# First-layer attention schedule: the value-output weight products are moved into the start-up order

A Trainium2 kernel in raw Bass, reviewed for correctness before it was run.

## The reference

~~~python
import numpy as np
import jax
import jax.numpy as jnp
def _softmax(x, axis=-1):
    return jax.nn.softmax(x, axis=axis)
def _gelu(x):
    return jax.nn.gelu(x, approximate=True)
def _silu(x):
    return jax.nn.silu(x)
def _sigmoid(x):
    return jax.nn.sigmoid(x)
def _layernorm(x, axis=-1, eps=1e-05):
    m = jnp.mean(x, axis=axis, keepdims=True)
    v = jnp.var(x, axis=axis, keepdims=True)
    return (x - m) / jnp.sqrt(v + eps)
def _scatter_add(tgt, idx, src, axis=0):
    return tgt.at[idx].add(src)
def _segment_sum(src, seg, n):
    return jax.ops.segment_sum(src, seg, n)
kernel_name = 'mk_flamingo_gated_d2_seqx_r8_1b9f37'
def setup_inputs(seed: int=0):
    np.random.seed(seed)
    _w = jnp.asarray
    def _rec_inputs():
        import jax
        import jax.numpy as jnp
        _rk = jax.random.key(seed)
        x = -0.0003929 + 0.9999 * jax.random.normal(jax.random.fold_in(_rk, 1), (16, 128, 256), jnp.float32)
        _lenS = 128 - jax.random.randint(jax.random.fold_in(_rk, 7), (16,), 0, max(1, 128 // 4) + 1, jnp.int32)
        _lenS2 = 128 - jax.random.randint(jax.random.fold_in(_rk, 8), (16,), 0, max(1, 128 // 4) + 1, jnp.int32)
        _ctx_1024P = jax.random.normal(jax.random.fold_in(_rk, 11), (16, 16, 128), jnp.float32)
        _ctx_1024c = jax.random.dirichlet(jax.random.fold_in(_rk, 511), 0.3 * jnp.ones((16,), jnp.float32), (16, 128))
        _ctx_1024t = jnp.einsum('bsk,bkd->bsd', _ctx_1024c, _ctx_1024P)
        _ctx_1024t = _ctx_1024t * jax.lax.rsqrt(jnp.mean(jnp.square(_ctx_1024t)) + 1e-12) * 0.953939
        ctx_1024 = 0.000227908 + 0.99994 * (_ctx_1024t + 0.3 * jax.random.normal(jax.random.fold_in(_rk, 611), (16, 128, 128), jnp.float32))
        _validS = jnp.arange(128)[None, :] < _lenS[:, None]
        _validS2 = jnp.arange(128)[None, :] < _lenS2[:, None]
        _causal = jnp.tril(jnp.ones((128, 128), dtype=bool))
        mask_BxS2_bf1 = jnp.ones((16, 128), dtype=bool)
        _g = jax.random.normal(jax.random.fold_in(_rk, 9001), (2, 2), jnp.float32)
        _g = jnp.sign(_g) * jnp.maximum(jnp.abs(_g), 1.0) + (_g == 0) * 1.0
        g_xattn = _g[0]
        g_ffn = _g[1]
        return (x, ctx_1024, mask_BxS2_bf1, g_xattn, g_ffn)
    x, ctx_1024, mask_BxS2_bf1, g_xattn, g_ffn = _rec_inputs()
    def _L0_xattn_setup():
        import jax, jax.numpy as jnp
        import numpy as np
        EPS = 1e-05
        def rmsnorm(x, g, eps=EPS):
            var = jnp.mean(jnp.square(x), axis=-1, keepdims=True)
            return x * jax.lax.rsqrt(var + eps) * g
        key = jax.random.key(seed)
        ks = jax.random.split(key, 8)
        B, Sq, Skv = (2, 512, 64)
        dim, cdim, H, D = (256, 128, 16, 128)
        inner = H * D
        s = lambda f: 1.0 / np.sqrt(f)
        return {'hidden_states': jax.random.normal(ks[0], (B, Sq, dim), jnp.float32), 'encoder_hidden_states': jax.random.normal(ks[1], (B, Skv, cdim), jnp.float32), 'Wq': jax.random.normal(ks[2], (dim, inner), jnp.float32) * s(dim), 'Wk': jax.random.normal(ks[3], (cdim, inner), jnp.float32) * s(cdim), 'Wv': jax.random.normal(ks[4], (cdim, inner), jnp.float32) * s(cdim), 'Wo': jax.random.normal(ks[5], (inner, dim), jnp.float32) * s(inner), 'gq': jnp.ones((D,), jnp.float32), 'gk': jnp.ones((D,), jnp.float32)}
    _L0_xattn_all = _L0_xattn_setup()
    _L0_xattn_in = {k: v for k, v in _L0_xattn_all.items() if k in ('Wq', 'Wk', 'Wv', 'Wo', 'gq', 'gk')}
    del _L0_xattn_all
    def _L0_ffn_setup():
        import jax, jax.numpy as jnp
        import numpy as np
        BLOCK_SIZE = 32
        HIDDEN_SIZE = 256
        MLP_DIM = 2048
        NVFP4_LUT = jnp.array([0.0, 0.5, 1.0, 1.5, 2.0, 3.0, 4.0, 6.0, 0.0, -0.5, -1.0, -1.5, -2.0, -3.0, -4.0, -6.0], dtype=jnp.float32)
        def dequant_nvfp4(W_packed, scales, block=BLOCK_SIZE):
            N = W_packed.shape[0]
            low = W_packed & 15
            high = W_packed >> 4 & 15
            idx = jnp.stack([low, high], axis=-1).reshape(N, -1)
            vals = NVFP4_LUT[idx]
            K = vals.shape[1]
            vals = vals.reshape(N, K // block, block) * scales[:, :, None]
            return vals.reshape(N, K)
        key = jax.random.key(seed)
        ks = jax.random.split(key, 7)
        x = jax.random.normal(ks[0], (4, 32, HIDDEN_SIZE), dtype=jnp.float32)
        gate_W_packed = jax.random.randint(ks[1], (MLP_DIM, HIDDEN_SIZE // 2), 0, 32, dtype=jnp.int32)
        gate_scales = jax.random.uniform(ks[2], (MLP_DIM, HIDDEN_SIZE // BLOCK_SIZE), dtype=jnp.float32) * 0.1 + 0.001
        up_W_packed = jax.random.randint(ks[3], (MLP_DIM, HIDDEN_SIZE // 2), 0, 32, dtype=jnp.int32)
        up_scales = jax.random.uniform(ks[4], (MLP_DIM, HIDDEN_SIZE // BLOCK_SIZE), dtype=jnp.float32) * 0.1 + 0.001
        down_W_packed = jax.random.randint(ks[5], (HIDDEN_SIZE, MLP_DIM // 2), 0, 32, dtype=jnp.int32)
        down_scales = jax.random.uniform(ks[6], (HIDDEN_SIZE, MLP_DIM // BLOCK_SIZE), dtype=jnp.float32) * 0.1 + 0.001
        return {'x': x, 'gate_W_packed': gate_W_packed, 'gate_scales': gate_scales, 'up_W_packed': up_W_packed, 'up_scales': up_scales, 'down_W_packed': down_W_packed, 'down_scales': down_scales}
    _L0_ffn_all = _L0_ffn_setup()
    _L0_ffn_in = {k: v for k, v in _L0_ffn_all.items() if k in ('gate_W_packed', 'gate_scales', 'up_W_packed', 'up_scales', 'down_W_packed', 'down_scales')}
    del _L0_ffn_all
    def _L1_xattn_setup():
        import jax, jax.numpy as jnp
        import numpy as np
        N_HEADS = 16
        N_KV_HEADS = 8
        HEAD_DIM = 128
        D_TEXT = 256
        D_VISION = 128
        GROUPS = N_HEADS // N_KV_HEADS
        key = jax.random.key(seed)
        ks = jax.random.split(key, 6)
        B, T_text, T_vis = (4, 256, 72)
        text_hidden = jax.random.normal(ks[0], (B, T_text, D_TEXT), dtype=jnp.float32)
        vision_tokens = jax.random.normal(ks[1], (B, T_vis, D_VISION), dtype=jnp.float32)
        vision_mask = jnp.ones((B, T_vis), dtype=bool)
        s = 0.02
        Wq = jax.random.normal(ks[2], (D_TEXT, N_HEADS * HEAD_DIM), dtype=jnp.float32) * s
        Wk = jax.random.normal(ks[3], (D_VISION, N_KV_HEADS * HEAD_DIM), dtype=jnp.float32) * s
        Wv = jax.random.normal(ks[4], (D_VISION, N_KV_HEADS * HEAD_DIM), dtype=jnp.float32) * s
        Wo = jax.random.normal(ks[5], (N_HEADS * HEAD_DIM, D_TEXT), dtype=jnp.float32) * s
        return {'text_hidden': text_hidden, 'vision_tokens': vision_tokens, 'vision_mask': vision_mask, 'Wq': Wq, 'Wk': Wk, 'Wv': Wv, 'Wo': Wo}
    _L1_xattn_all = _L1_xattn_setup()
    _L1_xattn_in = {k: v for k, v in _L1_xattn_all.items() if k in ('Wq', 'Wk', 'Wv', 'Wo')}
    del _L1_xattn_all
    def _L1_ffn_setup():
        import jax, jax.numpy as jnp
        import numpy as np
        H = 256
        I_MOE = 176
        I_SH = 704
        E = 8
        TOP_K = 2
        B, S = (1, 256)
        def _silu_and_mul(gu, inter):
            return jax.nn.silu(gu[..., :inter]) * gu[..., inter:]
        key = jax.random.key(seed)
        ks = jax.random.split(key, 7)
        sc = 0.02
        return {'hidden_states': jax.random.normal(ks[0], (B, S, H), jnp.float32), 'W_router': jax.random.normal(ks[1], (E, H), jnp.float32) * sc, 'W_sgate': jax.random.normal(ks[2], (1, H), jnp.float32) * sc, 'Ws_gate_up': jax.random.normal(ks[3], (H, 2 * I_SH), jnp.float32) * sc, 'Ws_down': jax.random.normal(ks[4], (I_SH, H), jnp.float32) * sc, 'We_gate_up': jax.random.normal(ks[5], (E, H, 2 * I_MOE), jnp.float32) * sc, 'We_down': jax.random.normal(ks[6], (E, I_MOE, H), jnp.float32) * sc}
    _L1_ffn_all = _L1_ffn_setup()
    _L1_ffn_in = {k: v for k, v in _L1_ffn_all.items() if k in ('W_router', 'W_sgate', 'Ws_gate_up', 'Ws_down', 'We_gate_up', 'We_down')}
    del _L1_ffn_all
    return {'x': x, 'ctx_1024': ctx_1024, 'mask_BxS2_bf1': mask_BxS2_bf1, 'g_xattn': g_xattn, 'g_ffn': g_ffn, 'L0_xattn_Wq': _L0_xattn_in['Wq'], 'L0_xattn_Wk': _L0_xattn_in['Wk'], 'L0_xattn_Wv': _L0_xattn_in['Wv'], 'L0_xattn_Wo': _L0_xattn_in['Wo'], 'L0_xattn_gq': _L0_xattn_in['gq'], 'L0_xattn_gk': _L0_xattn_in['gk'], 'L0_ffn_gate_W_packed': _L0_ffn_in['gate_W_packed'], 'L0_ffn_gate_scales': _L0_ffn_in['gate_scales'], 'L0_ffn_up_W_packed': _L0_ffn_in['up_W_packed'], 'L0_ffn_up_scales': _L0_ffn_in['up_scales'], 'L0_ffn_down_W_packed': _L0_ffn_in['down_W_packed'], 'L0_ffn_down_scales': _L0_ffn_in['down_scales'], 'L1_xattn_Wq': _L1_xattn_in['Wq'], 'L1_xattn_Wk': _L1_xattn_in['Wk'], 'L1_xattn_Wv': _L1_xattn_in['Wv'], 'L1_xattn_Wo': _L1_xattn_in['Wo'], 'L1_ffn_W_router': _L1_ffn_in['W_router'], 'L1_ffn_W_sgate': _L1_ffn_in['W_sgate'], 'L1_ffn_Ws_gate_up': _L1_ffn_in['Ws_gate_up'], 'L1_ffn_Ws_down': _L1_ffn_in['Ws_down'], 'L1_ffn_We_gate_up': _L1_ffn_in['We_gate_up'], 'L1_ffn_We_down': _L1_ffn_in['We_down']}
def reference(x, ctx_1024, mask_BxS2_bf1, g_xattn, g_ffn, L0_xattn_Wq, L0_xattn_Wk, L0_xattn_Wv, L0_xattn_Wo, L0_xattn_gq, L0_xattn_gk, L0_ffn_gate_W_packed, L0_ffn_gate_scales, L0_ffn_up_W_packed, L0_ffn_up_scales, L0_ffn_down_W_packed, L0_ffn_down_scales, L1_xattn_Wq, L1_xattn_Wk, L1_xattn_Wv, L1_xattn_Wo, L1_ffn_W_router, L1_ffn_W_sgate, L1_ffn_Ws_gate_up, L1_ffn_Ws_down, L1_ffn_We_gate_up, L1_ffn_We_down):
    import jax
    import jax.numpy as jnp
    def _L0_xattn_ref(hidden_states, encoder_hidden_states, Wq, Wk, Wv, Wo, gq, gk):
        import jax, jax.numpy as jnp
        import numpy as np
        EPS = 1e-05
        def rmsnorm(x, g, eps=EPS):
            var = jnp.mean(jnp.square(x), axis=-1, keepdims=True)
            return x * jax.lax.rsqrt(var + eps) * g
        B, Sq, _ = hidden_states.shape
        Skv = encoder_hidden_states.shape[1]
        D = gq.shape[0]
        H = Wq.shape[1] // D
        scale = 1.0 / np.sqrt(D)
        q = (hidden_states @ Wq).reshape(B, Sq, H, D)
        k = (encoder_hidden_states @ Wk).reshape(B, Skv, H, D)
        v = (encoder_hidden_states @ Wv).reshape(B, Skv, H, D)
        q = rmsnorm(q, gq)
        k = rmsnorm(k, gk)
        scores = jnp.einsum('bqhd,bkhd->bhqk', q, k) * scale
        attn = jax.nn.softmax(scores, axis=-1)
        out = jnp.einsum('bhqk,bkhd->bqhd', attn, v)
        out = out.reshape(B, Sq, H * D)
        return out @ Wo
    def _L0_ffn_ref(x, gate_W_packed, gate_scales, up_W_packed, up_scales, down_W_packed, down_scales):
        import jax, jax.numpy as jnp
        import numpy as np
        BLOCK_SIZE = 32
        HIDDEN_SIZE = 256
        MLP_DIM = 2048
        NVFP4_LUT = jnp.array([0.0, 0.5, 1.0, 1.5, 2.0, 3.0, 4.0, 6.0, 0.0, -0.5, -1.0, -1.5, -2.0, -3.0, -4.0, -6.0], dtype=jnp.float32)
        def dequant_nvfp4(W_packed, scales, block=BLOCK_SIZE):
            N = W_packed.shape[0]
            low = W_packed & 15
            high = W_packed >> 4 & 15
            idx = jnp.stack([low, high], axis=-1).reshape(N, -1)
            vals = NVFP4_LUT[idx]
            K = vals.shape[1]
            vals = vals.reshape(N, K // block, block) * scales[:, :, None]
            return vals.reshape(N, K)
        B, S, H = x.shape
        xt = x.reshape(B * S, H)
        Wg = dequant_nvfp4(gate_W_packed, gate_scales)
        Wu = dequant_nvfp4(up_W_packed, up_scales)
        Wd = dequant_nvfp4(down_W_packed, down_scales)
        gate = jnp.einsum('th,nh->tn', xt, Wg)
        up = jnp.einsum('th,nh->tn', xt, Wu)
        gelu = jnp.tanh(0.7978845608028654 * (gate + 0.044715 * gate ** 3)) * gate * 0.5 + gate * 0.5
        inter = gelu * up
        out = jnp.einsum('tn,hn->th', inter, Wd)
        return out.reshape(B, S, H)
    def _L1_xattn_ref(text_hidden, vision_tokens, vision_mask, Wq, Wk, Wv, Wo):
        import jax, jax.numpy as jnp
        import numpy as np
        N_HEADS = 16
        N_KV_HEADS = 8
        HEAD_DIM = 128
        D_TEXT = 256
        D_VISION = 128
        GROUPS = N_HEADS // N_KV_HEADS
        B, T_text, _ = text_hidden.shape
        T_vis = vision_tokens.shape[1]
        scale = jnp.float32(np.sqrt(HEAD_DIM))
        q = (text_hidden @ Wq).reshape(B, T_text, N_HEADS, HEAD_DIM).transpose(0, 2, 1, 3)
        k = (vision_tokens @ Wk).reshape(B, T_vis, N_KV_HEADS, HEAD_DIM).transpose(0, 2, 1, 3)
        v = (vision_tokens @ Wv).reshape(B, T_vis, N_KV_HEADS, HEAD_DIM).transpose(0, 2, 1, 3)
        k = jnp.repeat(k, GROUPS, axis=1)
        v = jnp.repeat(v, GROUPS, axis=1)
        scores = jnp.einsum('bhtd,bhsd->bhts', q, k) / scale
        mask = vision_mask[:, None, None, :]
        scores = jnp.where(mask, scores, -jnp.inf)
        attn = jax.nn.softmax(scores, axis=-1)
        attn = jnp.nan_to_num(attn, nan=0.0)
        out = jnp.einsum('bhts,bhsd->bhtd', attn, v)
        out = out.transpose(0, 2, 1, 3).reshape(B, T_text, N_HEADS * HEAD_DIM)
        return out @ Wo
    def _L1_ffn_ref(hidden_states, W_router, W_sgate, Ws_gate_up, Ws_down, We_gate_up, We_down):
        import jax, jax.numpy as jnp
        import numpy as np
        H = 256
        I_MOE = 176
        I_SH = 704
        E = 8
        TOP_K = 2
        B, S = (1, 256)
        def _silu_and_mul(gu, inter):
            return jax.nn.silu(gu[..., :inter]) * gu[..., inter:]
        orig_shape = hidden_states.shape
        x = hidden_states.reshape(-1, H)
        T = x.shape[0]
        logits = x @ W_router.T
        probs = jax.nn.softmax(logits.astype(jnp.float32), axis=-1)
        rw, sel = jax.lax.top_k(probs, TOP_K)
        rw = rw.astype(x.dtype)
        combine = jnp.zeros((T, E), x.dtype).at[jnp.arange(T)[:, None], sel].add(rw)
        sh = _silu_and_mul(x @ Ws_gate_up, I_SH) @ Ws_down
        shared_out = sh * jax.nn.sigmoid(x @ W_sgate.T)
        gu = jnp.einsum('th,ehi->eti', x, We_gate_up)
        h = _silu_and_mul(gu, I_MOE)
        eo = jnp.einsum('eti,eih->eth', h, We_down)
        sparse_out = jnp.einsum('eth,te->th', eo, combine)
        return (shared_out + sparse_out).reshape(orig_shape)
    x = x + jnp.tanh(g_xattn[0]) * _L0_xattn_ref(_layernorm(x, axis=-1), ctx_1024, L0_xattn_Wq, L0_xattn_Wk, L0_xattn_Wv, L0_xattn_Wo, L0_xattn_gq, L0_xattn_gk)
    x = x + jnp.tanh(g_ffn[0]) * _L0_ffn_ref(_layernorm(x, axis=-1), L0_ffn_gate_W_packed, L0_ffn_gate_scales, L0_ffn_up_W_packed, L0_ffn_up_scales, L0_ffn_down_W_packed, L0_ffn_down_scales)
    x = x + jnp.tanh(g_xattn[1]) * _L1_xattn_ref(_layernorm(x, axis=-1), ctx_1024, mask_BxS2_bf1, L1_xattn_Wq, L1_xattn_Wk, L1_xattn_Wv, L1_xattn_Wo)
    x = x + jnp.tanh(g_ffn[1]) * _L1_ffn_ref(_layernorm(x, axis=-1), L1_ffn_W_router, L1_ffn_W_sgate, L1_ffn_Ws_gate_up, L1_ffn_Ws_down, L1_ffn_We_gate_up, L1_ffn_We_down)
    return x
_drawn_inputs = setup_inputs
def setup_inputs(seed=0):
    import zlib
    import numpy as np
    out = dict(_drawn_inputs(seed))
    spreads = {'g_ffn': (-1.0, 0.6), 'L0_xattn_gq': (1.0, 0.2), 'L0_xattn_gk': (1.0, 0.2)}
    factors = {'L1_xattn_Wq': 8.0,
     'L1_xattn_Wk': 8.0,
     'L1_xattn_Wv': 6.415,
     'L1_xattn_Wo': 6.33,
     'L1_ffn_W_router': 8.0,
     'L1_ffn_W_sgate': 8.0,
     'L1_ffn_Ws_gate_up': 8.0,
     'L1_ffn_Ws_down': 8.0,
     'L1_ffn_We_gate_up': 8.0,
     'L1_ffn_We_down': 8.0}
    for name, (base, spread) in spreads.items():
        noise = np.random.default_rng([zlib.crc32(name.encode()), seed]).standard_normal(out[name].shape)
        drawn = base * np.exp(spread * noise) if base else spread * noise
        out[name] = jnp.asarray(drawn.astype(out[name].dtype))
    for name, factor in factors.items():
        out[name] = (out[name] * factor).astype(out[name].dtype)
    return out
~~~

## The kernel before

This version passed the check below.

Parts that the change does not touch are left out, as marked.

~~~python
from contextlib import ExitStack
import concourse.bass as bass
from concourse import mybir
F32 = mybir.dt.float32
F32R = mybir.dt.float32r
I32 = mybir.dt.int32
U8 = mybir.dt.uint8
F8 = mybir.dt.float8e3
ALU = mybir.AluOpType
ACT = mybir.ActivationFunctionType
AX = mybir.AxisListType
P = 128
B = 16
D = 256
KD = D // P
H = 16
GB = 4
G = B // GB
N = GB * P
QH = 4
NQ = H // QH
EPS = 1e-5
MASKED = -float(2 ** 100)
SKV = 8
I_SH, I_MOE, E = 704, 176, 8
REST = I_SH % P
FULL = I_SH - REST
# ... lines 28 to 30 left out
class Core:
    def __init__(self, nc, ctx):
# ... lines 33 to 38 left out
        self.bank = [ctx.enter_context(nc.psum_tensor(f"bank{i}", [P, N], F32)) for i in range(8)]
        self.sems = []
        self.x_loaded = self.sem("x_loaded_first"), self.sem("x_loaded_rest")
    def sem(self, name):
        self.sems.append(self.nc.alloc_semaphore(name))
        return self.sems[-1]
    def recycle_semaphores(self, kept):
        self.nc.clear_and_free_semaphores([s for s in self.sems if s not in kept])
        self.sems = list(kept)
        self.nc.all_engine_barrier()
    def sb(self, name, shape, dt=F32):
        return self.ctx.enter_context(self.nc.sbuf_tensor(name, shape, dt))
    def two_views(self, name, shape, ctx):
        offset = (self.nc.sbuf_base + 31) // 32 * 32
        rounded = ctx.enter_context(self.nc.sbuf_tensor(f"{name}_lo", shape, F32R))
# ... lines 54 to 100 left out
class EarlyWeights:
    def __init__(self, nc, core, offset, a):
        def at(name, shape, first):
            return nc.alloc_sbuf_tensor_at(name, shape, F32, offset=offset + 4 * first)
        self.v, self.k, self.o = at("v_early", [P, SKV * P], 0), at("k_early", [P, SKV * P], SKV * P), at("o_early", [P, H, D], 2 * SKV * P)
        self.ctx = at("ctx_early", [P, B, P], 2 * SKV * P + H * D)
# ... lines 107 to 114 left out
def prepare_second(nc, core, Wq, w, a, early, norm):
    kv, rep = SKV, H // SKV
    nq_t, nk_t, nv_t = KD * H // 4, kv // 4, kv // 4
    with ExitStack() as ctx:
        def sb(name, shape, dt=F32):
            return ctx.enter_context(nc.sbuf_tensor(f"{name}_p1", shape, dt))
# ... lines 121 to 127 left out
        filled, hi_done, drained, split_done = (sem(n) for n in ("bank_filled", "hi_done", "transposes_drained", "split_done"))
        q_t = sb("q_t", [P, H, KD, P])
        k_t = sb("k_t", [P, kv, P])
        maskrow, maskcol8 = sb("maskrow", [P, B * P], U8), sb("maskcol8", [P, B], U8)
        loaded_c, loaded_m = early.loaded["c"], sem("loaded_m")
        units = [("v_t", i) for i in range(nv_t)] + [("k_t", i) for i in range(nk_t)]
        units += [("ctx", i) for i in range(G)] + [("vo", i) for i in range(H // 2)]
        units += [("q_t", i) for i in range(nq_t)] + [("m", i) for i in range(KD * H // 4)]
        def is_product(n):
            return units[n][0] in ("vo", "m")
        def before(n):
            return sum(is_product(k) == is_product(n) for k in range(n))
        with nc.Block() as block:
            @block.sync
            def _(sp):
                for k in range(KD):
                    sp.dma_start(q_raw[:, k, :], Wq[k * P:(k + 1) * P]).then_inc(loaded_q[k], 16)
                sp.dma_start(maskrow[:, :], a["mask_BxS2_bf1"].rearrange("b s -> (b s)").partition_broadcast(P)).then_inc(loaded_m, 16)
                with nc.allow_non_contiguous_dma("2 KB of mask, transposed"):
                    sp.dma_start(maskcol8[:, :], a["mask_BxS2_bf1"].rearrange("b s -> s b")).then_inc(loaded_m, 16)
            @block.gpsimd
            def _(pool):
                norm.root(pool, 0)
            @block.tensor
            def _(pe):
                for n, (kind, i) in enumerate(units):
                    out = core.bank[n % 8]
                    if n >= 8:
                        pe.wait_ge(split_done if is_product(n - 8) else drained, before(n - 8) + 1)
                    if kind == "v_t":
                        pe.wait_ge(loaded_v, 16)
                        for a in range(4):
                            last = nc.tensor.transpose(out[:, a * P:(a + 1) * P], v_raw[:, (4 * i + a) * P:(4 * i + a + 1) * P], core.ident[:, :])
                    elif kind == "q_t":
                        for s in loaded_q:
                            pe.wait_ge(s, 16)
                        for a in range(4):
                            h, k = divmod(4 * i + a, KD)
                            last = nc.tensor.transpose(out[:, a * P:(a + 1) * P], q_raw[:, k, h * P:(h + 1) * P], core.ident[:, :])
                    elif kind == "k_t":
                        pe.wait_ge(loaded_k, 16)
                        for a in range(4):
                            last = nc.tensor.transpose(out[:, a * P:(a + 1) * P], k_raw[:, (4 * i + a) * P:(4 * i + a + 1) * P], core.ident[:, :])
                    elif kind == "ctx":
                        pe.wait_ge(loaded_c, 16)
                        for a in range(4):
                            last = nc.tensor.transpose(out[:, a * P:(a + 1) * P], ctx_raw[:, 4 * i + a, :], core.ident[:, :])
                    elif kind == "vo":
                        if i == 0:
                            pe.wait_ge(loaded_o, 16)
                            pe.wait_ge(drained, nv_t)
                        for a in range(2):
                            h = 2 * i + a
                            last = nc.tensor.matmul(out[:, a * D:(a + 1) * D], v_t[:, h // rep, :], o_raw[:, h, :], start=True, stop=True)
                    else:
                        pe.wait_ge(drained, nv_t + nk_t + G + i + 1)
                        for a in range(4):
                            h, k = divmod(4 * i + a, KD)
                            last = nc.tensor.matmul(out[:, a * P:(a + 1) * P], q_t[:, h, k, :], k_t[:, h // rep, :], start=True, stop=True)
                    last.then_inc(filled, 1)
            def target(kind, i, part):
                if kind == "vo":
                    return flat(w["vo"][part][:, 2 * i:2 * i + 2, :])
                return w["q"][part].rearrange("p k (h c) -> p h k c", c=P)[:, 2 * i:2 * i + 2, :, :]
            def bank_view(n, kind):
                return core.bank[n % 8][:, :].rearrange("p (h k c) -> p h k c", h=2, k=KD) if kind == "m" else core.bank[n % 8][:, :]
            @block.scalar
            def _(act):
                for n, (kind, i) in enumerate(units):
                    act.wait_ge(filled, n + 1)
                    if kind == "v_t":
                        nc.scalar.activation(flat(v_t[:, 4 * i:4 * i + 4, :]), core.bank[n % 8][:, :], ACT.Copy).then_inc(drained, 1)
                    elif kind == "q_t":
                        nc.scalar.activation(q_t[:, 2 * i:2 * i + 2, :, :].rearrange("p h k c -> p (h k c)"), core.bank[n % 8][:, :], ACT.Copy).then_inc(drained, 1)
                    elif kind == "ctx":
                        nc.scalar.activation(w["ctx_t"][:, i * N:(i + 1) * N], core.bank[n % 8][:, :], ACT.Copy).then_inc(drained, 1)
                    elif kind == "k_t":
                        nc.scalar.activation(flat(k_t[:, 4 * i:4 * i + 4, :]), core.bank[n % 8][:, :], ACT.Copy).then_inc(drained, 1)
                    else:
                        nc.scalar.activation(target(kind, i, 0), bank_view(n, kind), ACT.Copy).then_inc(hi_done, 1)
            @block.vector
            def _(dve):
                norm.statistics(dve, 0)
                dve.wait_ge(loaded_m, 32)
                nc.vector.tensor_scalar(w["bias"][:, :], maskrow[:, :], 1.0, -MASKED, ALU.subtract, ALU.mult)
                nc.vector.tensor_copy(w["mask_col"][:, :], maskcol8[:, :])
                for n, (kind, i) in enumerate(units):
                    if not is_product(n):
                        continue
                    dve.wait_ge(hi_done, before(n) + 1)
                    nc.vector.tensor_tensor(target(kind, i, 1), bank_view(n, kind), f32(target(kind, i, 0)),
                                            ALU.subtract).then_inc(split_done, 1)
def quad_order(j):
    text = """
        K0 S1 Kc0 X0 EX0 Sm1 W0 R0 Kq0 K1 K2 W1 Rp0 K3 EX1 Kc1 Kq1 Kc2 Kr0 Kc3 X1 T0 R1 Th0 Kq2 S2 Kr1 Tl0 Kq3
        Q0 C0 Rp1 T1 Q1 Kr2 S3 Qv0 Kr3 Sm2 Ch0 KN0 QT0 Cl0 Th1 Qv1 KH0 Qq0 W2 EX2 Sm3 QTc0 Tl1 Q2 R2 Qr0 EX3 C1
        Rp2 Qq1 QT1 Qv2 Q3 Ch1 R3 Qr1 T2 QTc1 Cl1 Qv3 Qq2 Qr2 KT0 Th2 KH1 Tl2 CT0 KTc0 W3 KH2 KT1 Rp3 QT2 C2 Qq3
        KH3 LNA0 KTc1 E0 QTc2 Ch2 E1 T3 KT2 Th3 KTc2 KT3 KTc3 Qp0 Qp1 Qp2 Cl2 QT3 Tl3 QTc3 LNB0 C3 Qr3 Ch3
        CT1 Cl3 Qp3 CN0 S4 Sm4"""
    only = {"LNA": 2, "LNB": 2, "X": 3, "CT": 2, "CN": NQ - 1, "E": NQ}
    order = []
    for word in text.split():
        name, i = word.rstrip("01234"), int(word[-1])
        if only.get(name, j) == j:
            order.append((name, i % GB, j + i // GB))
    return order
def second_order():
    early = {(0, 0): "LA0", (0, 1): "LA1", (0, 2): "PL0", (0, 3): "E0 E1", (1, 0): "NA0", (1, 1): "NA1", (1, 2): "LB0", (1, 3): "LB1", (2, 0): "LB2",
             (2, 1): "LB3", (2, 2): "X0 X1", (3, 1): "CM0"}
    late = {(0, 0): "RQ1", (0, 1): "RK0 LA2 LA3", (0, 2): "PL1", (0, 3): "SC0", (1, 0): "LM0 SC1", (1, 1): "NA2 NA3 SC2", (1, 2): "NM0 SC3",
            (1, 3): "NB0 NB1", (2, 0): "NB2 NB3", (2, 1): "NX0 NX1", (2, 3): "RT0 RL0", (3, 1): "RS0", (3, 2): "RQ0", (3, 3): "CN0"}
    early_last = {(0, 2): "PL0", (0, 3): "E0 E1", (1, 0): "NA0", (1, 1): "NA3"}
    late_last = {(0, 0): "RQ1", (0, 1): "RK0", (0, 2): "PL1", (0, 3): "SC0", (1, 0): "NA1 NA2 SC1", (1, 1): "NM0 SC2", (1, 2): "NB0 NB1 SC3",
                 (1, 3): "NB2 NB3", (2, 0): "NX0 NX1", (2, 1): "RT0 RL0", (2, 2): "RS0", (2, 3): "RQ0"}
    final = """
        T0 Th0 Tl0 W0 EX1 S2 R1 Rp1 Sm2 C0 Ch0 Cl0 EA2 RQ1
        T1 Th1 Tl1 W1 EX2 S3 R2 Rp2 Sm3 SH0 C1 Ch1 Cl1 EA3 RK0
        T2 Th2 Tl2 PL0 W2 EX3 R3 Rp3 SH1 C2 Ch2 Cl2 SH2 XF0 WB0
        T3 Th3 Tl3 W3 SH3 WB1 C3 Ch3 Cl3 WB2 SH4 XF1 WB3 SH5 PL1 E0 E1"""
    order = []
    def heads(names, i, k):
        group, j = divmod(k + i // GB - 1, NQ)
        if k + i // GB < G * NQ:
            order.extend((group, name, i % GB, j + 1) for name in names.split())
    def project(i, k):
        group, j = divmod(k - 1, NQ)
        if k < G * NQ:
            order.extend((group, name, i, j) for name in ("Q", "Qc"))
    def beside(words, g, routed):
        for word in words.split():
            name, i = word[:-1], int(word[-1])
            if name in ROUTE:
                if routed >= 0:
                    order.append((routed + 1, name, i, NQ - 1))
            elif name in NEXT:
                if g + 1 < G:
                    order.append((g, name, i, NQ - 1))
            elif g:
                order.append((g - 1, name, i, NQ))
    beside("LB0 LB1 LB2 LB3 X0 X1", -1, -1)
    for i in range(GB):
        project(i, 0)
    heads("S Sm EA EX", 0, 0)
    heads("S Sm EA", 1, 0)
    beside("CM0 CN0", -1, -1)
    order.append((0, "SR", 0, NQ - 1))
    heads("R Rp", 0, 0)
    project(0, 1)
    project(1, 1)
    for k in range(G * NQ - 1):
        g, q = divmod(k, NQ)
        routed = g - 1 if q else g - 2
        for i in range(GB):
            ahead, behind = ((early_last, late_last) if g == G - 1 else (early, late))
            heads("T Th Tl", i, k)
            beside(ahead.get((q, i), ""), g, routed)
            if k:
                heads("W", i, k)
            heads("EX", i + 1, k)
            heads("S", i + 2, k)
            heads("R Rp", i + 1, k)
            heads("Sm", i + 2, k)
            heads("C Ch Cl", i, k)
            beside(" ".join(w for w in behind.get((q, i), "").split() if w[:-1] != "SC"), g, routed)
            beside(" ".join(w for w in behind.get((q, i), "").split() if w[:-1] == "SC"), g, g - 2)
            heads("EA", i + 2, k)
            project(*((i + 2, k + 1) if i < 2 else (i - 2, k + 2)))
    for word in final.split():
        name, i = word.rstrip("0123456789"), int(word[-1])
        if name in ROUTE:
            order.append((G - 1, name, i, NQ - 1))
        elif name in ("SH", "XF", "WB", "E"):
            order.append((G - 1, name, i, NQ))
        else:
            heads(name, i, G * NQ - 1)
    return order
ROUTE = ("SR", "NA", "NM", "NB", "NX", "RT", "RL", "RS", "RQ", "RK", "PL", "SC")
NEXT = ("LNA", "LNB", "LA", "LM", "LB", "X", "CT", "CM", "CN")
PROJ = ("K", "Kc", "Kq", "Kr", "KN", "KH", "KT", "KTc", "Q", "Qc", "Qv", "Qq", "Qr", "Qp", "QT", "QTc")
WEIGHTS = ("WK", "WQ", "VT", "VTc", "VO", "VOc")
RING = ("X", "CT", "K", "Q", "KT", "QT", "SR", "NX", "RT", "RK", "XF", "VT", "VO")
DRAINED = {"Kc": "K", "Qc": "Q", "Qv": "Q", "KTc": "KT", "QTc": "QT", "RL": "RT", "PL": "RK", "VTc": "VT", "VOc": "VO"}
def orders_of():
    def each(j, *names):
        return [(name, i, j) for i in range(4) for name in names]
    pre = NQ - 1
    def listed(text):
        return [(word.rstrip("0123"), int(word[-1]), pre) for word in text.split()]
    start = listed("""
        WK0 CT0 CT1 LNA0 K0 Kc0 K1 Kc1 Kq0 LNB0 Kr0 K2 Kc2 Kq1 Kr1 K3 Kc3 Kq2 Kr2 WQ0 X0 X1 Kq3 Kr3 KN0 KH0 KH1 KH2 KH3 WK1 WQ1 VT0 VTc0 VT1 VTc1
        Q0 Qv0 Qq0 Q1 Qv1 Qq1 Qr0 Qp0 Q2 QT0 QTc0 Qv2 Qq2 Qr1 Qp1 Q3 QT1 QTc1 Qv3 Qq3 Qr2 Qp2 QT2 QTc2 Qr3 Qp3 QT3 QTc3
        KT0 KTc0 KT1 KTc1 KT2 KTc2 KT3 KTc3""")
    start += [("S", 0, NQ), ("Sm", 0, NQ), ("CN", 0, pre)] + listed("VT2 VTc2 VT3 VTc3")
    start += with_weights([s for s in quad_order(NQ) if s[0] not in ("W", "E")], {"Kc3": "VO0", "Tl0": "VOc0", "KTc3": "VO1", "QTc3": "VOc1", "Rp2": "WK2", "KH3": "WQ2"})
    body = [s for j in range(1, NQ + 1) for s in quad_order(j)]
    first = with_weights(quad_order(1), {"Kc3": "VO2", "Tl0": "VOc2", "KTc3": "VO3", "QTc3": "VOc3", "Rp2": "WK3", "KH3": "WQ3"})
    first += with_weights(quad_order(2), {"Kc3": "VO4", "Tl0": "VOc4", "KTc3": "VO5", "QTc3": "VOc5"}) + with_weights(quad_order(3), {"Qq2": "VO6", "Th2": "VOc6", "KTc3": "VO7", "QTc3": "VOc7"}) + quad_order(NQ)
    last = [s for j in range(1, NQ) for s in quad_order(j)
            if s[0] not in NEXT and not (j == NQ - 1 and s[0] in PROJ) and s[2] < NQ]
    last += [("LNF", 0, NQ)] + each(NQ, "W") + [("E", 0, NQ), ("E", 1, NQ)]
    return {"start": start, "first": first, "body": body, "last": last}
def with_weights(order, behind):
    out = []
    for name, i, j in order:
        out.append((name, i, j))
        for word in behind.get(f"{name}{i}", "").split():
            out.append((word[:-1], int(word[-1]), 0))
    return out
def attention(nc, core, block, layer, w, a, gate_up, norm, norm_after, packed, router):
    L = layer
    ctx_dram = a["ctx_1024"]
    with ExitStack() as ctx:
        def sb(name, shape, dt=F32):
            return ctx.enter_context(nc.sbuf_tensor(f"{name}_a{L}", shape, dt))
        def pair(name, shape):
            return [sb(f"{name}_{p}", shape, F32R) for p in ("hi", "lo")]
        sems = {}
        def sem(name):
            if name not in sems:
                sems[name] = core.sem(f"{name}_a{L}")
            return sems[name]
        q = sb("q", [P, 2, QH, N])
        probs = sb("probs", [P, 2, QH, P])
        pt = pair("pt", [P, QH * P])
        pc = pair("pc", [P, 2, GB, QH, P])
        xt = w["xt"] if L == 1 else pair("xt", [P, KD, N])
        cn = pair("cn", [P, GB, P])
        ctx_raw = sb("ctx_raw", [P, GB, P])
        xn = sb("xn", [P, GB, D])
        nmax = sb("nmax", [P, 2, QH])
        nbias = sb("nbias", [P, 2, QH])
        den = sb("den", [P, 2, QH])
        rden = sb("rden", [P, 2, QH])
        if L == 0:
            q_tok = sb("q_tok", [P, 2, QH * P])
            q_sq = sb("q_sq", [P, 2, QH * P])
            k_raw = sb("k_raw", [P, GB, QH * P])
            k_sq = sb("k_sq", [P, 2, QH * P])
            kt = sb("kt", [P, GB, QH * P])
            ct = pair("ct", [P, GB, P])
            small = sb("small", [P, 6])
            k_ss = sb("k_ss", [P, GB * QH])
            k_r = sb("k_r", [P, GB * QH])
            q_ss = sb("q_ss", [P, GB, QH])
            q_r = sb("q_r", [P, 2, GB, QH])
        else:
            cm = sb("cm", [P, GB, P])
            scores = probs
        out_bank = core.bank[0:2]
        proj_bank, s_bank, t_bank, c_bank = core.bank[2:4], core.bank[4:6], core.bank[6], core.bank[7]
        root = float(P) ** -0.5
        def out_of(b):
            return out_bank[b // 2][:, b % 2 * D:(b % 2 + 1) * D]
        def quads(g, j):
            return g * NQ + j
        def nth(per, m, i):
            return m * per + (i + 1)
        def round_of(name, g, j):
            if name in PROJ:
                return quads(g, j + 1)
            if name in NEXT:
                return g + 1
            if name in ROUTE:
                return max(g - 1, 0)
            if name == "E":
                return g
            if name in WEIGHTS:
                return 0
            return quads(g, j)
        per = {"X": 2, "CT": 2, "K": 4, "Q": 4, "KT": 4, "QT": 4, "NX": 2, "SR": 1, "RT": 1, "RK": 1, "XF": 2, "VT": 4, "VO": 8}
        filled = {n: sem(f"{n.lower()}_filled") for n in per if n not in ROUTE and n != "XF" and (L == 0 or n not in WEIGHTS)}
        released = {"X": sem("x_split"), "CT": sem("ct_split"), "K": sem("k_copied"), "KT": sem("kt_copied"),
                    "Q": sem("q_tok_copied" if L == 0 else "q_copied"), "QT": sem("q_copied")}
        if L == 0:
            released.update({"VT": sem("vt_copied"), "VO": sem("vo_split")})
            orders = orders_of()
            rings = {}
            for part, order in orders.items():
                ring = [s for s in order if s[0] in RING]
                shift = len(ring) % 2 if part == "start" else 0
                rings[part] = ring, {s: (n + shift) % 2 for n, s in enumerate(ring)}
            assert all(len(rings[part][0]) % 2 == 0 and rings[part][0][-2:] == rings["body"][0][-2:] for part in ("first", "body"))
        else:
            flat_order = second_order()
            flat_ring = [s for s in flat_order if s[1] in RING]
            released.update(router.released)
            released["XF"] = gate_up.released
        def walk(emit):
            if L == 0:
                for s in orders["start"]:
                    emit("start", -1, *s)
                for s in orders["first"]:
                    emit("first", 0, *s)
                with emit.engine.Fori(1, G - 1) as g:
                    for s in orders["body"]:
                        emit("body", g, *s)
                for s in orders["last"]:
                    emit("last", G - 1, *s)
            else:
                for g, *s in flat_order:
                    emit("flat", g, *s)
        def bank_of(part, g, name, i, j):
            fill = (DRAINED.get(name, name), i, j)
            if L == 0:
                return proj_bank[rings[part][1][fill]] if fill in rings[part][1] else None
            return proj_bank[flat_ring.index((g, *fill)) % 2] if (g, *fill) in flat_ring else None
        @block.sync
        def _(sp):
            def load(g):
                src = ctx_dram[bass.ds(g * GB, GB)].rearrange("b s c -> s b c")
                sp.dma_start(ctx_raw[:, :, :], src).then_inc(sem("ctx_loaded"), 16)
            load(0)
            if L == 0:
                def columns(t):
                    return slice(t * QH * P, (t + 1) * QH * P)
                def tokens(m):
                    own = slice(m * GB, (m + 1) * GB)
                    sp.dma_start(core.x[:, own, :], a["x"][own].rearrange("b s d -> s b d")).then_inc(core.x_loaded[m > 0], 16)
                def keys_of(t):
                    sp.dma_start(w["k_raw"][:, columns(t)], a["L0_xattn_Wk"][:, columns(t)]).then_inc(sem(f"wk_loaded{t}"), 16)
                def queries_of(t):
                    sp.dma_start(w["q_raw"][:, :, columns(t)], a["L0_xattn_Wq"].rearrange("(k p) n -> p k n", p=P)[:, :, columns(t)]).then_inc(sem(f"wq_loaded{t}"), 16)
                keys_of(0)
                tokens(0)
                queries_of(0)
                sp.dma_start(small[:, 4:5], a["L0_xattn_gq"].rearrange("(p a) -> p a", a=1)).then_inc(sem("gains_loaded"), 16)
                sp.dma_start(small[:, 5:6], a["L0_xattn_gk"].rearrange("(p a) -> p a", a=1)).then_inc(sem("gains_loaded"), 16)
                keys_of(1)
                queries_of(1)
                sp.dma_start(w["v_raw"][:, :], a["L0_xattn_Wv"]).then_inc(sem("wv_loaded"), 16)
                sp.dma_start(w["o_raw"][:, :, :], a["L0_xattn_Wo"].rearrange("(h d) e -> d h e", d=P)).then_inc(sem("wo_loaded"), 16)
                for t in range(2, NQ):
                    keys_of(t)
                    queries_of(t)
                for m in range(1, G):
                    tokens(m)
                sp.dma_start(small[:, 0:2], a["g_xattn"].partition_broadcast(P)).then_inc(sem("small_loaded"), 16)
                sp.dma_start(small[:, 2:4], a["g_ffn"].partition_broadcast(P)).then_inc(sem("small_loaded"), 16)
            if L == 1:
                router.load(sp)
            with sp.Fori(1, G) as g:
                sp.wait_ge(sem("cn_ready"), g)
                load(g)
            sp.wait_ge(filled["Q"], 4 * G * NQ)
            if L == 0:
                packed.load(sp)
            else:
                gate_up.load(sp, a)
        @block.tensor
        def _(pe):
            def bank_free(part, g, step):
                if L == 1:
                    at = flat_ring.index((g, *step))
                    if at >= 2:
                        gb, n, i, j = flat_ring[at - 2]
                        pe.wait_ge(released[n], nth(per[n], round_of(n, gb, j), i))
                    return proj_bank[at % 2]
                ring, slots = rings[part]
                at = ring.index(step)
                if at < 2 and part == "start":
                    return proj_bank[slots[step]]
                if at >= 2:
                    before, gb = ring, g
                elif part == "first":
                    before, gb = rings["start"][0], -1
                else:
                    before, gb = rings["body"][0], g - 1
                n, i, j = before[at - 2]
                pe.wait_ge(released[n], nth(per[n], round_of(n, gb, j), i))
                return proj_bank[slots[step]]
            def step(part, g, name, i, j):
                m = round_of(name, g, j)
                if name in RING:
                    bank = bank_free(part, g, (name, i, j))
                if name in ROUTE:
                    router.tensor_step(pe, name, m, i, bank if name in RING else None)
                    return
                if name == "XF":
                    gate_up.transpose_tokens(0, i, bank)
                    return
                if name == "X":
                    if i == 0:
                        pe.wait_ge(sem("xn_ready"), m + 1)
                    for b in range(GB):
                        last = nc.tensor.transpose(bank[:, b * P:(b + 1) * P], xn[:, b, i * P:(i + 1) * P], core.ident[:, :])
                elif name == "VT":
                    if i == 0:
# ... lines 515 to 613 left out
        def _(act):
            def step(part, g, name, i, j):
# ... lines 616 to 673 left out
                elif name == "Ch":
                    act.wait_ge(sem("c_filled"), nth(4, m, i))
                    nc.scalar.activation(flat(pc[0][:, j % 2, i, :, :]), c_bank[:, :], ACT.Copy).then_inc(sem("pc_hi_ready"), 1)
                elif name == "CN":
                    if L == 0:
                        act.wait_ge(sem("ctx_loaded"), m * 16 + 16)
# ... lines 680 to 687 left out
        def _(dve):
            def step(part, g, name, i, j):
# ... lines 690 to 750 left out
                elif name == "Qr":
# ... lines 752 to 755 left out
                    nc.vector.tensor_scalar(q_ss[:, i, :], q_ss[:, i, :], P * EPS, None, ALU.add).then_inc(sem("q_ss_ready"), 1)
                elif name == "Sm":
                    dve.wait_ge(sem("s_filled"), nth(4, m, i))
                    if L == 0:
# ... lines 760 to 787 left out
                elif name == "CM":
                    dve.wait_ge(sem("ctx_loaded"), m * 16 + 16)
                    mask = w["mask_col"][:, bass.ds(m * GB, GB)].unsqueeze(2).to_broadcast([P, GB, P])
                    nc.vector.tensor_tensor(cm[:, :, :], ctx_raw[:, :, :], mask, ALU.mult).then_inc(sem("ctx_masked"), 1)
                elif name == "CN":
                    dve.wait_ge(sem("cn_hi_ready"), m + 1)
                    src = ctx_raw if L == 0 else cm
                    nc.vector.tensor_tensor(flat(cn[1][:, :, :]), flat(src[:, :, :]), f32(flat(cn[0][:, :, :])),
                                            ALU.subtract).then_inc(sem("cn_ready"), 1)
                elif name == "E":
# ... lines 798 to 801 left out
                    nc.vector.scalar_tensor_tensor(out=here, in0=out_bank[i][:, :], scalar=core.gates[:, L:L + 1], in1=here,
                                                   op0=ALU.mult, op1=ALU.add).then_inc(sem("out_read"), 1)
            for first in ["pc_ready", "out_read"] + (["k_summed"] if L == 0 else []):
                dve.sem_inc(sem(first), credit(first))
            step.engine = dve
            walk(step)
# ... lines 808 to 853 left out
def flamingo(nc, a, out):
    with ExitStack() as whole:
# ... lines 856 to 858 left out
        for layer in range(2):
# ... lines 860 to 863 left out
            else:
                whole.enter_context(nc.sbuf_tensor("router_space", [P, ROUTER_SPACE // 4], F32))
                router = Router(nc, core, a, shared_space)
            home = (nc.sbuf_base + 31) // 32 * 32
            with ExitStack() as ctx:
                def pair(name, shape):
                    return [ctx.enter_context(nc.sbuf_tensor(f"{name}_{p}{layer}", shape, F32R)) for p in ("hi", "lo")]
                def sb(name, shape, dt=F32):
                    return ctx.enter_context(nc.sbuf_tensor(f"{name}{layer}", shape, dt))
# ... lines 873 to 903 left out
class PackedWeights:
    BLOCK = 32
    CODE_BITS = 0xB8 - 256 << 24
    W = 3 * P
# ... lines 908 to 930 left out
    LOADS = 7
# ... lines 932 to 980 left out
def feed_forward(nc, core, early, norm, packed):
    NT = NF0 // P
    LAG = 2
    with ExitStack() as ctx:
        def sb(name, shape, dt=F32):
            return ctx.enter_context(nc.sbuf_tensor(f"{name}_f0", shape, dt))
# ... lines 987 to 989 left out
        def sem(name):
            if name not in sems:
                sems[name] = core.sem(f"{name}_f0")
            return sems[name]
# ... lines 994 to 1017 left out
        def group_order(finish, prepare):
            rest = ["FLUSH 0"] + [f"D {i}" for i in range(NT - LAG, NT)]
            order = []
            for i in range(NT):
# ... lines 1022 to 1027 left out
                order += steps(*(ahead if finish else late).get(i, []), groups=1) if prepare else []
            return order + (steps(*rest, "E 0", "E 1") if not prepare else [])
        start = steps("SC 0", "CO 0", "VA 0", "LNB 0", "CO 1", "VA 1", "X 0", "X 1", "DG 0", "DD 0", "CO 2", "DG 1", "DD 1", "VA 2", "CO 3") + group_order(False, True)
        orders = {"start": start, "body": group_order(True, True), "last": group_order(True, False)}
# ... lines 1032 to 1050 left out
        def wait_past(engine, semaphore, count):
            if not isinstance(count, int) or count > 0:
                engine.wait_ge(semaphore, count)
        with nc.Block() as block:
# ... lines 1055 to 1217 left out
REGION = 17 * P
TILES = (2 * B * P + E * (P - 1)) // P
PAY = D + 2
SLOTS = 6
DUP = 64
TAIL = I_MOE - P
STACK = DUP + TAIL
TOGETHER = 3
NF = E + 1
ROUTER_SPACE = 33792
class Router:
    def __init__(self, nc, core, a, offset):
# ... lines 1230 to 1260 left out
        self.rows_in = nc.dram_tensor("rows_in", (E * REGION, PAY), F32, kind="Internal").ap()
# ... lines 1262 to 1383 left out
    def gpsimd_step(self, pool, name, m, i, bank):
        nc, before, tri, base = self.nc, self.before, self.tri, self.base
        if name == "SR":
            nc.gpsimd.memset(f32(self.ones[:, :]), 1.0).then_inc(self.ones_made, 1)
            nc.gpsimd.memset(f32(before[:, :]), 1.0).then_inc(self.ones_made, 1)
            nc.gpsimd.memset(tri[:, :, :], 1.0).then_inc(self.tri_made, 1)
            for tile, pattern, first, lanes in ((self.pay[:, :, D:D + 1], [[2 * P, B]], 0, 2), (self.facts[:, 2, :, :], [[0, GB], [1, E]], 0, 0),
                                                (base[:, 0, :], [[REGION, E]], 0, 0), (self.lane[:, :], [[0, 1]], 0, 1),
                                                (self.spill[:, :], [[P, 40]], 2 * B * P, 1), (self.number[:, :], [[1, 40]], 0, 0)):
                nc.gpsimd.iota(tile, pattern, base=first, channel_multiplier=lanes, allow_small_or_imprecise_dtypes=True).then_inc(self.counted, 1)
            pool.wait_ge(self.ones_made, 2)
            nc.gpsimd.affine_select(out=before[:, :], in_=f32(before[:, :]), compare_op=ALU.is_gt, fill=0.0, base=0,
# ... lines 1396 to 1406 left out
def routed_feed_forward(nc, core, block, a, out_dram, gate_up, router, home, attended):
    sems = {}
    def sem(name):
        if name not in sems:
            sems[name] = core.sem(f"{name}_f1")
        return sems[name]
# ... lines 1413 to 1435 left out
    ds = [at("ds_hi", router.end, [P, SLOTS, D], F32R), ds_lo]
    expert_f, first, local, expert_i, row_i = [at(n, router.scratch + 160 * k, [P, 40], t) for k, (n, t) in enumerate(
        (("expert_f", F32), ("first", F32), ("local", F32), ("expert_i", I32), ("row_i", I32)))]
    past, pad_rows = at("past", router.scratch + 800, [P, 40, E]), at("pad_rows", router.scratch + 2080, [P, PAY])
    number, spill, goal, dest, base = router.number, router.spill, router.goal, router.dest, router.base
# ... lines 1441 to 1448 left out
    rows_out = nc.dram_tensor("rows_out", (2 * B * P + TILES * P, D), F32, kind="Internal").ap()
    by_token = rows_out[0:2 * B * P].rearrange("(b s r) d -> s b (r d)", s=P, r=2)
    out_bank, misc, g_bank, u_bank = core.bank[0:2], core.bank[2:4], core.bank[4:6], core.bank[6:8]
    AHEAD = 15
    LAST = G - 1
# ... lines 1454 to 1526 left out
    def _(sp):
# ... lines 1528 to 1554 left out
        for m in range(G):
            if m == 2:
                sp.wait_ge(sem("ge_filled"), TILES)
            sp.dma_start(y_tok[m], by_token[:, m * GB:(m + 1) * GB, :]).then_inc(sem(f"y_back{m}"), 16)
        def store(first, batches):
            sp.dma_start(out_dram[first:first + batches].rearrange("b s d -> s b d"), core.x[:, first:first + batches, :]).then_inc(sem("stored"), 16)
        for m in range(LAST):
            sp.wait_ge(sem("combined"), m + 1)
# ... lines 1563 to 1735 left out
    def _(dve):
# ... lines 1737 to 1743 left out
        def table():
# ... lines 1745 to 1759 left out
            chained(nc.vector.tensor_tensor(over, over, nt.unsqueeze(1).to_broadcast([P, 40, E]), ALU.mult))
            chained(nc.vector.tensor_reduce(first[:, :], over, AX.X, ALU.add))
            chained(nc.vector.tensor_tensor(local[:, :], number[:, :], first[:, :], ALU.subtract))
            chained(nc.vector.scalar_tensor_tensor(out=local[:, :], in0=expert_f[:, :], scalar=float(E), in1=local[:, :], op0=ALU.is_lt, op1=ALU.mult))
            chained(nc.vector.tensor_scalar(goal[:, :], expert_f[:, :], float(E), n[:, 0:1], ALU.is_ge, ALU.mult))
            chained(nc.vector.scalar_tensor_tensor(out=expert_f[:, :], in0=expert_f[:, :], scalar=float(E), in1=expert_f[:, :], op0=ALU.is_lt, op1=ALU.mult))
            chained(nc.vector.scalar_tensor_tensor(out=first[:, :], in0=expert_f[:, :], scalar=float(REGION), in1=goal[:, :], op0=ALU.mult, op1=ALU.add))
            nc.vector.tensor_copy(expert_i[:, :], expert_f[:, :])
            nc.vector.scalar_tensor_tensor(out=row_i[:, :], in0=local[:, :], scalar=float(P), in1=first[:, :], op0=ALU.mult,
                                           op1=ALU.add).then_inc(sem("table_ready"), 1)
        for step in order:
# ... lines 1771 to 1879 left out
_INS = ["x", "ctx_1024", "mask_BxS2_bf1", "g_xattn", "g_ffn",
# ... lines 1881 to 1884 left out
def kernel(**inputs):
# ... lines 1886 to 1890 left out
    for name in _INS:
# ... lines 1892 to 1895 left out
        aps[name] = nc.dram_tensor(f"in_{name}", v.shape, mybir.dt.from_np(v.dtype), kind="ExternalInput").ap()
    out = nc.dram_tensor("out", (B, P, D), F32, kind="ExternalOutput").ap()
# ... lines 1898 to 1901 left out
~~~

## The change

The eight VO products, which fold Wv and Wo into one weight per head, now all stand in the start-up order; VO2 to VO7 move there out of group 0's quads. They fill the TensorE gaps between the first query projections, transposes and key transposes. All four VT transposes now run before the first Q, so every product has its operand ready. Group 0's order then carries only the remaining key and query weight steps, WK3 and WQ3.

~~~diff
--- before.py
+++ after.py
@@ -314,15 +314,15 @@
     def listed(text):
         return [(word.rstrip("0123"), int(word[-1]), pre) for word in text.split()]
     start = listed("""
         WK0 CT0 CT1 LNA0 K0 Kc0 K1 Kc1 Kq0 LNB0 Kr0 K2 Kc2 Kq1 Kr1 K3 Kc3 Kq2 Kr2 WQ0 X0 X1 Kq3 Kr3 KN0 KH0 KH1 KH2 KH3 WK1 WQ1 VT0 VTc0 VT1 VTc1
-        Q0 Qv0 Qq0 Q1 Qv1 Qq1 Qr0 Qp0 Q2 QT0 QTc0 Qv2 Qq2 Qr1 Qp1 Q3 QT1 QTc1 Qv3 Qq3 Qr2 Qp2 QT2 QTc2 Qr3 Qp3 QT3 QTc3
-        KT0 KTc0 KT1 KTc1 KT2 KTc2 KT3 KTc3""")
-    start += [("S", 0, NQ), ("Sm", 0, NQ), ("CN", 0, pre)] + listed("VT2 VTc2 VT3 VTc3")
-    start += with_weights([s for s in quad_order(NQ) if s[0] not in ("W", "E")], {"Kc3": "VO0", "Tl0": "VOc0", "KTc3": "VO1", "QTc3": "VOc1", "Rp2": "WK2", "KH3": "WQ2"})
+        VT2 VTc2 VT3 VTc3 Q0 Qv0 Qq0 Q1 Qv1 Qq1 VO0 Qr0 Qp0 VOc0 Q2 QT0 QTc0 VO1 Qv2 Qq2 VOc1 Qr1 Qp1 Q3 QT1 QTc1 VO2 Qv3 Qq3 VOc2 Qr2 Qp2
+        VO3 QT2 QTc2 VOc3 Qr3 Qp3 QT3 QTc3 VO4 KT0 KTc0 VOc4 VO5 KT1 KTc1 VOc5 KT2 KTc2 VO6 KT3 KTc3 VOc6""")
+    start += [("S", 0, NQ), ("Sm", 0, NQ), ("CN", 0, pre)]
+    start += with_weights([s for s in quad_order(NQ) if s[0] not in ("W", "E")], {"KTc3": "VO7", "QTc3": "VOc7", "Rp2": "WK2", "KH3": "WQ2"})
     body = [s for j in range(1, NQ + 1) for s in quad_order(j)]
-    first = with_weights(quad_order(1), {"Kc3": "VO2", "Tl0": "VOc2", "KTc3": "VO3", "QTc3": "VOc3", "Rp2": "WK3", "KH3": "WQ3"})
-    first += with_weights(quad_order(2), {"Kc3": "VO4", "Tl0": "VOc4", "KTc3": "VO5", "QTc3": "VOc5"}) + with_weights(quad_order(3), {"Qq2": "VO6", "Th2": "VOc6", "KTc3": "VO7", "QTc3": "VOc7"}) + quad_order(NQ)
+    first = with_weights(quad_order(1), {"Rp2": "WK3", "KH3": "WQ3"})
+    first += [s for j in range(2, NQ + 1) for s in quad_order(j)]
     last = [s for j in range(1, NQ) for s in quad_order(j)
             if s[0] not in NEXT and not (j == NQ - 1 and s[0] in PROJ) and s[2] < NQ]
     last += [("LNF", 0, NQ)] + each(NQ, "W") + [("E", 0, NQ), ("E", 1, NQ)]
     return {"start": start, "first": first, "body": body, "last": last}
~~~

## The check

The check is the build for the chip, then a run in the instruction-level simulator with its race detector on. The run must end, and the outputs must be finite and agree with the reference within bounds. The ways it can end:

A. it passes
B. a data race: two accesses to the same memory (SBUF, PSUM or DRAM) that nothing orders, a PSUM bank conflict among them
C. a semaphore race: a wait that different increments can meet, or an increment or clear that is not ordered with a wait and can change what the wait sees
D. deadlock or hang: instructions wait on each other for ever, whether the build finds the cycle, the simulator stops, or the run times out
E. NaN or inf turns up in an output or on the way
F. wrong values: finite, but they differ from the reference by more than the check allows
G. a read of memory that was never written or still holds another tile's data, or an access out of bounds
H. the build refuses the kernel: no space, an operand or instruction that the hardware rules do not allow, or a check of the builder such as low-precision accumulation
I. the chip stops the program with an error

## The review, before the run

The change edits only the lists built in `orders_of`. Each compute engine walks the same list and acts on names it recognises. The risk is therefore in how words become steps, in the two-bank ring, and in the fill and release counts.

**Parsing of the new words (least trusted).** The new words sit inside `listed(...)`, whose unchanged body is `(word.rstrip("0123"), int(word[-1]), pre)`.
- `VO0` to `VO3` and `VOc0` to `VOc3` parse as `("VO", i, 3)` and `("VOc", i, 3)`.
- The digits 4, 5 and 6 are not in the strip set. `VO4` becomes `("VO4", 4, 3)` and `VOc4` becomes `("VOc4", 4, 3)`. The same happens to 5 and 6.
- Earlier these indices went through `with_weights`, which splits with `word[:-1]` and handles any digit. `VO7` still does, giving `("VO", 7, 0)`.

**What a step named "VO4" does.**
- It is not in `RING`, so `[s for s in order if s[0] in RING]` drops it and `bank_free` is not called.
- `round_of` falls through to `quads(g, j)` without error, and `bank_of` returns None.
- Every engine's `step` already receives names meant for other engines, so its chain must ignore unknown names. No engine emits anything, and the build has no reason to object.
- Six steps vanish: three fills and three drains.

**Counts.**
- TensorE emits VO0, VO1, VO2, VO3 and VO7, which is five increments of `filled["VO"]`.
- The drain VOc7 has i = 7, m = 0 and per = 8, so by `nth` it needs `0 * 8 + 8 = 8`. Its wait line is in an omitted part, but the other drains use this form, as in `act.wait_ge(sem("c_filled"), nth(4, m, i))`. The semaphore stops at 5 and the drain never starts.
- `released["VO"]` (`vo_split`) reaches 4.
- The start ring ends KT3, VO7, QT3. The first ring fill of `first` looks back two places to VO7 and waits for `nth(8, 0, 7) = 8` on `vo_split`. TensorE stops there as well.
- Nothing else supplies the missing counts, because `first` no longer contains any VO step.

**Ring order up to that point, closed.**
- VO1 waits for Q2's release by Qv2. Qv2 follows QTc0 in the drain order, and QT0 is issued before VO1, so it can proceed.
- VO2 waits for Q3's release by Qv3, which is the same shape behind QT1.
- QT0, QT1, QT2 and QT3 follow VO0, VO1, VO2 and VO3 by two ring places. VOc0 to VOc3 each precede the corresponding QT in the list.
- VO7 looks back to KT2, and QT3 looks back to KT3. KTc2 and KTc3 come earlier in the list.
- No cycle appears before VOc7.

**Parity assertion, closed.** The quads contribute 16, 18, 18 and 16 ring entries to `first`, an even total. Its last two entries equal the body's KT3 and QT3. `start` has its own `shift`. The assertion passes and does not notice the lost fills.

**Bank lookup, closed.** VO0 to VO3 carry j = 3 in both fill and drain, and VO7 carries j = 0 in both. Each `bank_of` lookup finds its fill.

**Operands.** All VT steps now precede VO0. `wv_loaded` and `wo_loaded` come from loads queued ahead of the t = 2 and 3 weights, and neither load depends on this order. Buffer placement is partly omitted, but `v_t` and `o_raw` previously had to live into group 0's third quad, so earlier use looks safe.

**Data consequences.** Products for heads 8 to 13 would never be written. `start` excludes W, so no W step reads `w["vo"]` before the blocked wait. A read of unwritten memory or a wrong value would require VOc7 to pass, and its count prevents that.

**Numerics and shapes.** These are unchanged for the products that are issued.

Chances: A 2%, B 2%, C 1%, D 88%, E 1%, F 1%, G 2%, H 3%, I 0%.

Forecast: D

## The result

The version deadlocked.

~~~text
DeadlockException: Deadlock detected!
simulate(): machine quiescent with 25 timeline(s) still parked — deadlock:
  core 0 I-18230: parked on SemWait { wait: SyncWait { sync_type: semaphore, id: 140, ant_name: Some("cn_ready_a0"), wait_mode: sem_ge_reg, wait_value: None, wait_reg: Some("SP_SP___fori_79_i_snap_82") }, receive_overhead_ns: 0 }
  core 0 I-2931: parked on SemWait { wait: SyncWait { sync_type: semaphore, id: 118, ant_name: Some("vo_filled_a0"), wait_mode: sem_ge_imm, wait_value: Some(8), wait_reg: None }, receive_overhead_ns: 8 }
  core 0 I-2933: parked on DeviceAcquire { device: Engine { engine: Activation, component: WAIT_STAGE }, role: OTHER, parts: DeviceParts { mask: 65535, mode: 0 } }
  core 0 I-2935: parked on DeviceAcquire { device: Engine { engine: Activation, component: WAIT_STAGE }, role: OTHER, parts: DeviceParts { mask: 65535, mode: 0 } }
  core 0 I-2937: parked on DeviceAcquire { device: Engine { engine: Activation, component: WAIT_STAGE }, role: OTHER, parts: DeviceParts { mask: 65535, mode: 0 } }
  core 0 I-2938: parked on DeviceAcquire { device: Engine { engine: Activation, component: WAIT_STAGE }, role: OTHER, parts: DeviceParts { mask: 65535, mode: 0 } }
  core 0 I-2939: parked on DeviceAcquire { device: Engine { engine: Activation, component: WAIT_STAGE }, role: OTHER, parts: DeviceParts { mask: 65535, mode: 0 } }
  core 0 I-2940: parked on DeviceAcquire { device: Engine { engine: Activation, component: WAIT_STAGE }, role: OTHER, parts: DeviceParts { mask: 65535, mode: 0 } }
  core 0 I-2942: parked on DeviceAcquire { device: Engine { engine: Activation, component: WAIT_STAGE }, role: OTHER, parts: DeviceParts { mask: 65535, mode: 0 } }
  core 0 I-3976: parked on SemWait { wait: SyncWait { sync_type: semaphore, id: 161, ant_name: Some("vo_hi_a0"), wait_mode: sem_ge_imm, wait_value: Some(8), wait_reg: None }, receive_overhead_ns: 7 }
  core 0 I-3978: parked on DeviceAcquire { device: Engine { engine: DVE, component: WAIT_STAGE }, role: OTHER, parts: DeviceParts { mask: 65535, mode: 0 } }
  core 0 I-3980: parked on DeviceAcquire { device: Engine { engine: DVE, component: WAIT_STAGE }, role: OTHER, parts: DeviceParts { mask: 65535, mode: 0 } }
  core 0 I-3982: parked on DeviceAcquire { device: Engine { engine: DVE, component: WAIT_STAGE }, role: OTHER, parts: DeviceParts { mask: 65535, mode: 0 } }
  core 0 I-3984: parked on DeviceAcquire { device: Engine { engine: DVE, component: WAIT_STAGE }, role: OTHER, parts: DeviceParts { mask: 65535, mode: 0 } }
[cut]
~~~

## The repair

A later version passed the same check. Against the failing version:

~~~diff
--- before.py
+++ after.py
@@ -306,19 +306,19 @@
 PROJ = ("K", "Kc", "Kq", "Kr", "KN", "KH", "KT", "KTc", "Q", "Qc", "Qv", "Qq", "Qr", "Qp", "QT", "QTc")
 WEIGHTS = ("WK", "WQ", "VT", "VTc", "VO", "VOc")
 RING = ("X", "CT", "K", "Q", "KT", "QT", "SR", "NX", "RT", "RK", "XF", "VT", "VO")
 DRAINED = {"Kc": "K", "Qc": "Q", "Qv": "Q", "KTc": "KT", "QTc": "QT", "RL": "RT", "PL": "RK", "VTc": "VT", "VOc": "VO"}
 def orders_of():
     def each(j, *names):
         return [(name, i, j) for i in range(4) for name in names]
     pre = NQ - 1
     def listed(text):
-        return [(word.rstrip("0123"), int(word[-1]), pre) for word in text.split()]
+        return [(word[:-1], int(word[-1]), pre) for word in text.split()]
     start = listed("""
         WK0 CT0 CT1 LNA0 K0 Kc0 K1 Kc1 Kq0 LNB0 Kr0 K2 Kc2 Kq1 Kr1 K3 Kc3 Kq2 Kr2 WQ0 X0 X1 Kq3 Kr3 KN0 KH0 KH1 KH2 KH3 WK1 WQ1 VT0 VTc0 VT1 VTc1
         VT2 VTc2 VT3 VTc3 Q0 Qv0 Qq0 Q1 Qv1 Qq1 VO0 Qr0 Qp0 VOc0 Q2 QT0 QTc0 VO1 Qv2 Qq2 VOc1 Qr1 Qp1 Q3 QT1 QTc1 VO2 Qv3 Qq3 VOc2 Qr2 Qp2
         VO3 QT2 QTc2 VOc3 Qr3 Qp3 QT3 QTc3 VO4 KT0 KTc0 VOc4 VO5 KT1 KTc1 VOc5 KT2 KTc2 VO6 KT3 KTc3 VOc6""")
     start += [("S", 0, NQ), ("Sm", 0, NQ), ("CN", 0, pre)]
     start += with_weights([s for s in quad_order(NQ) if s[0] not in ("W", "E")], {"KTc3": "VO7", "QTc3": "VOc7", "Rp2": "WK2", "KH3": "WQ2"})
     body = [s for j in range(1, NQ + 1) for s in quad_order(j)]
     first = with_weights(quad_order(1), {"Rp2": "WK3", "KH3": "WQ3"})
     first += [s for j in range(2, NQ + 1) for s in quad_order(j)]
~~~

## Why

**Cause.** The diff puts `VO4`, `VO5`, `VO6` and their drains `VOc4`, `VOc5`, `VOc6` into the text that `listed` parses. That parser strips only four digits:

`return [(word.rstrip("0123"), int(word[-1]), pre) for word in text.split()]`

`VO3` becomes `("VO", 3, 3)`. `VO4` keeps its digit and becomes `("VO4", 4, 3)`, and the other five words go the same way. Before the change, every VO word went through `with_weights`, which takes `word[:-1]` and accepts any digit. `VO7` and `VOc7` still go that way.

A step named `VO4` is not in `RING`, and no engine acts on it. TensorE therefore issues VO0 to VO3 and VO7. The drains that remain are VOc0 to VOc3 and VOc7.

**How the message arises.** In list order, the lost VO4 to VO6 stand first, inside the listed text. VO7 and VOc7 come later, in the part of `start` built from `quad_order(NQ)`. VOc7 is the waiter. The increments it needs should come from fills that precede it in the list.

- ScalarE: VOc7 waits for `nth(8, 0, 7)` = 8. TensorE can raise `vo_filled_a0` to only 5. The tool shows the wait on `vo_filled_a0` with value 8, and later Activation instructions queued behind it at `WAIT_STAGE`.
- VectorE: its part of VOc7 waits for `vo_hi_a0` to reach 8. Four drains came before. A fifth would follow only if ScalarE passed its own VOc7, and five is still short of 8. The tool shows this wait too.
- SP: it is parked on `cn_ready_a0`. The CN step in `start` supplies 1, and the next CN is in group 0's third quad, beyond VOc7. By that count SP is in trip g = 2 of its `Fori`. The register's value is not printed.

No later step supplies the missing increments, since the changed `first` holds no VO. This is a set of missing increments, not a cycle of engines each holding what another needs. SP's wait is downstream of it.

By the code, TensorE should stop at K0 in `first`. K0 looks back two ring places to VO7 and needs 8 on `vo_split`, which reaches 4. The printed report is cut before any TensorE line, so this is inferred.

**The repair.** One line changes: `word.rstrip("0123")` becomes `word[:-1]`. Every word in the listed text ends in exactly one digit, so words ending in 0 to 3 parse as before. The six lost words become `("VO", 4, 3)` to `("VOc", 6, 3)`. The three fills return to the ring, `vo_filled_a0` and `vo_hi_a0` can reach 8, and all eight products are issued.

This is a cure: no wait is weakened or removed. The repair diff touches nothing else, so the new order of the VT and VO steps and the removal of the VO words from `first` were not at fault in themselves. The later version passed with them unchanged.

**Not settled.** The semaphores' values at the stop are not printed. The VO branches of the TensorE, ScalarE and VectorE steps are left out above, so the count of 5 comes from the order lists. The two printed waits for 8, and the pass after a one-line parser change, agree with it.

## On a chip

The fault would hang a chip too, because the missing increments are absent from the instruction streams themselves and nothing later can raise either semaphore to 8. This rests on the code and on the Trainium skill's "Debugging Trainium Hangs", which lists unsatisfiable semaphore waits as a cause of kernel hangs; no chip run is shown.

## The review in hindsight

The review was right in both cause and letter. The deciding step was to run the unchanged `rstrip("0123")` on the new words and to see that "The digits 4, 5 and 6 are not in the strip set", while the older path used `word[:-1]`. It then followed the misnamed step through `RING`, `round_of` and `bank_of`, which showed that the build had no reason to object. Last, it counted five fills against a wait for 8, the number the tool printed for `vo_filled_a0`.

It did not mention VectorE's own wait for 8 on `vo_hi_a0`, but that branch is left out above. Its prediction that TensorE stops on `vo_split` fits the code, yet lies beyond the cut in the report. The parity assertion it closed did hold, since the run took place, and ScalarE's reaching its wait for 8 agrees with the finding of no cycle before VOc7.

## What to carry to other kernels

When entries move from one schedule list to another, check that the destination's parser accepts every name and index in them, even if the parser itself is not in the diff. Here `listed`, `with_weights` and `quad_order` split words in three different ways. Where a dispatcher ignores unknown names, a misparsed word silently deletes work, so count the fills and drains that come out of the parsed list against the largest wait. The parity assertion here does not do this: it covers the `first` and `body` rings, while the three fills vanished from `start`, whose odd or even length `shift` absorbs.
